# Last tile's Gram transpose split into halves with one copy moved to the Scalar engine, and a new order for the closing layer-2 products

A Trainium2 kernel in raw Bass, reviewed for correctness before it was run.

## The reference

~~~python
import numpy as np
import jax
import jax.numpy as jnp
def _softmax(x, axis=-1):
    return jax.nn.softmax(x, axis=axis)
def _gelu(x):
    return jax.nn.gelu(x, approximate=True)
def _silu(x):
    return jax.nn.silu(x)
def _sigmoid(x):
    return jax.nn.sigmoid(x)
def _layernorm(x, axis=-1, eps=1e-05):
    m = jnp.mean(x, axis=axis, keepdims=True)
    v = jnp.var(x, axis=axis, keepdims=True)
    return (x - m) / jnp.sqrt(v + eps)
def _scatter_add(tgt, idx, src, axis=0):
    return tgt.at[idx].add(src)
def _segment_sum(src, seg, n):
    return jax.ops.segment_sum(src, seg, n)
kernel_name = 'mk_dlrm_tower_d1_rec_r8_55f27a'
def setup_inputs(seed: int=0):
    np.random.seed(seed)
    _w = jnp.asarray
    def _rec_inputs():
        import jax
        import jax.numpy as jnp
        _tk = jax.random.key(seed)
        ids = jnp.stack([jax.random.randint(jax.random.fold_in(_tk, 200 + f), (2048,), 0, v, jnp.int32) for f, v in enumerate([1000, 1000, 12500, 1000, 1250, 125000, 1250, 12500, 1000, 1250, 12500, 1000, 12500, 1000, 1250, 1000, 1250, 12500, 1000, 12500, 1000, 1250, 12500, 1250, 1000, 1000])], axis=1)
        tbl_0 = 0.05 * jax.random.normal(jax.random.fold_in(_tk, 500 + 0), (1000, 128), jnp.float32)
        tbl_1 = 0.05 * jax.random.normal(jax.random.fold_in(_tk, 500 + 1), (1000, 128), jnp.float32)
        tbl_2 = 0.05 * jax.random.normal(jax.random.fold_in(_tk, 500 + 2), (12500, 128), jnp.float32)
        tbl_3 = 0.05 * jax.random.normal(jax.random.fold_in(_tk, 500 + 3), (1000, 128), jnp.float32)
        tbl_4 = 0.05 * jax.random.normal(jax.random.fold_in(_tk, 500 + 4), (1250, 128), jnp.float32)
        tbl_5 = 0.05 * jax.random.normal(jax.random.fold_in(_tk, 500 + 5), (125000, 128), jnp.float32)
        tbl_6 = 0.05 * jax.random.normal(jax.random.fold_in(_tk, 500 + 6), (1250, 128), jnp.float32)
        tbl_7 = 0.05 * jax.random.normal(jax.random.fold_in(_tk, 500 + 7), (12500, 128), jnp.float32)
        tbl_8 = 0.05 * jax.random.normal(jax.random.fold_in(_tk, 500 + 8), (1000, 128), jnp.float32)
        tbl_9 = 0.05 * jax.random.normal(jax.random.fold_in(_tk, 500 + 9), (1250, 128), jnp.float32)
        tbl_10 = 0.05 * jax.random.normal(jax.random.fold_in(_tk, 500 + 10), (12500, 128), jnp.float32)
        tbl_11 = 0.05 * jax.random.normal(jax.random.fold_in(_tk, 500 + 11), (1000, 128), jnp.float32)
        tbl_12 = 0.05 * jax.random.normal(jax.random.fold_in(_tk, 500 + 12), (12500, 128), jnp.float32)
        tbl_13 = 0.05 * jax.random.normal(jax.random.fold_in(_tk, 500 + 13), (1000, 128), jnp.float32)
        tbl_14 = 0.05 * jax.random.normal(jax.random.fold_in(_tk, 500 + 14), (1250, 128), jnp.float32)
        tbl_15 = 0.05 * jax.random.normal(jax.random.fold_in(_tk, 500 + 15), (1000, 128), jnp.float32)
        tbl_16 = 0.05 * jax.random.normal(jax.random.fold_in(_tk, 500 + 16), (1250, 128), jnp.float32)
        tbl_17 = 0.05 * jax.random.normal(jax.random.fold_in(_tk, 500 + 17), (12500, 128), jnp.float32)
        tbl_18 = 0.05 * jax.random.normal(jax.random.fold_in(_tk, 500 + 18), (1000, 128), jnp.float32)
        tbl_19 = 0.05 * jax.random.normal(jax.random.fold_in(_tk, 500 + 19), (12500, 128), jnp.float32)
        tbl_20 = 0.05 * jax.random.normal(jax.random.fold_in(_tk, 500 + 20), (1000, 128), jnp.float32)
        tbl_21 = 0.05 * jax.random.normal(jax.random.fold_in(_tk, 500 + 21), (1250, 128), jnp.float32)
        tbl_22 = 0.05 * jax.random.normal(jax.random.fold_in(_tk, 500 + 22), (12500, 128), jnp.float32)
        tbl_23 = 0.05 * jax.random.normal(jax.random.fold_in(_tk, 500 + 23), (1250, 128), jnp.float32)
        tbl_24 = 0.05 * jax.random.normal(jax.random.fold_in(_tk, 500 + 24), (1000, 128), jnp.float32)
        tbl_25 = 0.05 * jax.random.normal(jax.random.fold_in(_tk, 500 + 25), (1000, 128), jnp.float32)
        _rk = jax.random.fold_in(_tk, 7)
        r_dense_proj = -0.000520686 + 1.00062 * jax.random.normal(jax.random.fold_in(_rk, 101), (2048, 128), jnp.float32)
        W_top1 = 0.0405887 * jax.random.normal(jax.random.fold_in(_tk, 801), (607, 512), jnp.float32)
        W_top2 = 0.0441942 * jax.random.normal(jax.random.fold_in(_tk, 802), (512, 256), jnp.float32)
        W_top3 = 0.0625 * jax.random.normal(jax.random.fold_in(_tk, 803), (256, 1), jnp.float32)
        b_top1 = jnp.zeros((512,), jnp.float32)
        b_top2 = jnp.zeros((256,), jnp.float32)
        return (r_dense_proj, ids, tbl_0, tbl_1, tbl_2, tbl_3, tbl_4, tbl_5, tbl_6, tbl_7, tbl_8, tbl_9, tbl_10, tbl_11, tbl_12, tbl_13, tbl_14, tbl_15, tbl_16, tbl_17, tbl_18, tbl_19, tbl_20, tbl_21, tbl_22, tbl_23, tbl_24, tbl_25, W_top1, b_top1, W_top2, b_top2, W_top3)
    r_dense_proj, ids, tbl_0, tbl_1, tbl_2, tbl_3, tbl_4, tbl_5, tbl_6, tbl_7, tbl_8, tbl_9, tbl_10, tbl_11, tbl_12, tbl_13, tbl_14, tbl_15, tbl_16, tbl_17, tbl_18, tbl_19, tbl_20, tbl_21, tbl_22, tbl_23, tbl_24, tbl_25, W_top1, b_top1, W_top2, b_top2, W_top3 = _rec_inputs()
    def _L0_rec_setup():
        import jax, jax.numpy as jnp
        import numpy as np
        key = jax.random.key(seed)
        k1, k2 = jax.random.split(key)
        B, N_SPARSE, D = (2048, 26, 128)
        dense_proj = jax.random.normal(k1, (B, D), dtype=jnp.float32)
        sparse_embs = jax.random.normal(k2, (B, N_SPARSE, D), dtype=jnp.float32)
        return {'dense_proj': dense_proj, 'sparse_embs': sparse_embs}
    _L0_rec_all = _L0_rec_setup()
    _L0_rec_in = {k: v for k, v in _L0_rec_all.items() if k in ()}
    del _L0_rec_all
    return {'r_dense_proj': r_dense_proj, 'ids': ids, 'tbl_0': tbl_0, 'tbl_1': tbl_1, 'tbl_2': tbl_2, 'tbl_3': tbl_3, 'tbl_4': tbl_4, 'tbl_5': tbl_5, 'tbl_6': tbl_6, 'tbl_7': tbl_7, 'tbl_8': tbl_8, 'tbl_9': tbl_9, 'tbl_10': tbl_10, 'tbl_11': tbl_11, 'tbl_12': tbl_12, 'tbl_13': tbl_13, 'tbl_14': tbl_14, 'tbl_15': tbl_15, 'tbl_16': tbl_16, 'tbl_17': tbl_17, 'tbl_18': tbl_18, 'tbl_19': tbl_19, 'tbl_20': tbl_20, 'tbl_21': tbl_21, 'tbl_22': tbl_22, 'tbl_23': tbl_23, 'tbl_24': tbl_24, 'tbl_25': tbl_25, 'W_top1': W_top1, 'b_top1': b_top1, 'W_top2': W_top2, 'b_top2': b_top2, 'W_top3': W_top3}
def reference(r_dense_proj, ids, tbl_0, tbl_1, tbl_2, tbl_3, tbl_4, tbl_5, tbl_6, tbl_7, tbl_8, tbl_9, tbl_10, tbl_11, tbl_12, tbl_13, tbl_14, tbl_15, tbl_16, tbl_17, tbl_18, tbl_19, tbl_20, tbl_21, tbl_22, tbl_23, tbl_24, tbl_25, W_top1, b_top1, W_top2, b_top2, W_top3):
    import jax
    import jax.numpy as jnp
    def _L0_rec_ref(dense_proj, sparse_embs):
        import jax, jax.numpy as jnp
        import numpy as np
        all_vecs = jnp.concatenate([dense_proj[:, None, :], sparse_embs], axis=1)
        n = all_vecs.shape[1]
        interactions = jnp.einsum('bnd,bmd->bnm', all_vecs, all_vecs)
        rows, cols = np.triu_indices(n, k=1)
        interact_flat = interactions[:, rows, cols]
        return jnp.concatenate([dense_proj, interact_flat], axis=1)
    e = jnp.stack([tbl_0[ids[:, 0]], tbl_1[ids[:, 1]], tbl_2[ids[:, 2]], tbl_3[ids[:, 3]], tbl_4[ids[:, 4]], tbl_5[ids[:, 5]], tbl_6[ids[:, 6]], tbl_7[ids[:, 7]], tbl_8[ids[:, 8]], tbl_9[ids[:, 9]], tbl_10[ids[:, 10]], tbl_11[ids[:, 11]], tbl_12[ids[:, 12]], tbl_13[ids[:, 13]], tbl_14[ids[:, 14]], tbl_15[ids[:, 15]], tbl_16[ids[:, 16]], tbl_17[ids[:, 17]], tbl_18[ids[:, 18]], tbl_19[ids[:, 19]], tbl_20[ids[:, 20]], tbl_21[ids[:, 21]], tbl_22[ids[:, 22]], tbl_23[ids[:, 23]], tbl_24[ids[:, 24]], tbl_25[ids[:, 25]]], axis=1)
    z = _L0_rec_ref(r_dense_proj, e)
    z = z.reshape(z.shape[0], -1)
    h = jnp.concatenate([z, r_dense_proj], axis=1)
    h = jnp.maximum(h @ W_top1 + b_top1, 0.0)
    h = jnp.maximum(h @ W_top2 + b_top2, 0.0)
    y = h @ W_top3
    return y
_drawn_inputs = setup_inputs
def setup_inputs(seed=0):
    import zlib
    import numpy as np
    out = dict(_drawn_inputs(seed))
    spreads = {'b_top1': (0.0, 0.1), 'b_top2': (0.0, 0.1)}
    factors = {}
    for name, (base, spread) in spreads.items():
        noise = np.random.default_rng([zlib.crc32(name.encode()), seed]).standard_normal(out[name].shape)
        drawn = base * np.exp(spread * noise) if base else spread * noise
        out[name] = jnp.asarray(drawn.astype(out[name].dtype))
    for name, factor in factors.items():
        out[name] = (out[name] * factor).astype(out[name].dtype)
    return out
~~~

## The kernel before

This version passed the check below.

~~~python
from contextlib import ExitStack
import numpy as np
import concourse.bass as bass
from concourse import mybir
F32 = mybir.dt.float32
F32R = mybir.dt.float32r
I32 = mybir.dt.int32
ACT = mybir.ActivationFunctionType
ALU = mybir.AluOpType
P = 128
D = 128
TABLES = 26
VECS = TABLES + 1
LOOKUPS = 8
LOOK_ROWS = 1000
LOOK_K = 125
LOOK_CH = LOOK_ROWS // LOOK_K
UNIT_CH = LOOK_CH // 2
RAWS = 4
SLOTS = 4
GATHERS = TABLES - LOOKUPS
ROWS = 1 + GATHERS
ROW = 28
HALF = ROW // 2
FOLD = HALF - 1
QUAD = 32
PAIRS = VECS * (VECS - 1) // 2
CHUNKS = 3
CHUNK = PAIRS // CHUNKS
GROUP = 4
GROUPS = -(-ROWS // GROUP)
DVE_GROUPS = (2,)
ACT_GROUPS = (0, 1, 3, 4)
PARTS = LOOKUPS // 2
GRAM_PARTS = tuple(QUAD * n // PARTS for n in range(PARTS + 1))
H1, H2 = 512, 256
def pair_rows(fields):
    vector = [0] + [1 + f for f in fields]
    rows = []
    for i in range(FOLD):
        for p in range(VECS):
            a, b = (p, i + HALF) if p < i + HALF else (i, p - FOLD)
            a, b = sorted((vector[a], vector[b]))
            rows.append(a * VECS - a * (a + 1) // 2 + b - a - 1)
    return np.array(rows)
def build(nc, dense, ids, look_ids, tables, look_tables, w1_dense, w1_pairs, b1, w2, b2, w3,
          fold_mask, identity, row_numbers, out):
    batch = dense.shape[0]
    tiles = batch // P
    pairs = tiles // 2
    assert tiles % 2 == 0 and pairs >= 3 and len(tables) == GATHERS and GROUPS == 5
    PAIR = 2 * P
    with ExitStack() as ctx:
        def sb(name, shape, dt=F32):
            return ctx.enter_context(nc.sbuf_tensor(name, shape, dt))
        def psum(name, shape):
            return ctx.enter_context(nc.psum_tensor(name, shape, F32))
        def sem(name):
            return ctx.enter_context(nc.semaphore(name))
        ids_sb = [sb(f"ids{j}", [P, GATHERS], I32) for j in range(2)]
        vecs = [sb(f"vecs{j}", [P, ROWS, D]) for j in range(2)]
        vecs_T = [sb(f"vecs_T{j}", [D, P, ROW]) for j in range(2)]
        raw = [sb(f"raw{k}", [P, LOOK_CH * D]) for k in range(RAWS)]
        look_hi = sb("look_hi", [LOOK_K, LOOKUPS, LOOK_CH, D], F32R)
        look_lo = sb("look_lo", [LOOK_K, LOOKUPS, LOOK_CH, D], F32R)
        assert LOOKUPS % 2 == 0 and LOOKUPS % SLOTS == 0
        STEP_IDS = LOOKUPS // 2
        step_ids = [sb(f"step_ids{a}", [P, STEP_IDS, PAIR], I32) for a in range(2)]
        onehot = sb("onehot", [LOOK_K, SLOTS, UNIT_CH, PAIR], F32R)
        looked = sb("looked", [D, LOOKUPS, PAIR])
        row_no = sb("row_no", [P, LOOK_CH])
        gram_rows = sb("gram_rows", [P, 2, FOLD, QUAD])
        pair_rows_sb = sb("pair_rows_sb", [P, PAIRS])
        dense_hi, dense_lo = sb("dense_hi", [D, PAIR], F32R), sb("dense_lo", [D, PAIR], F32R)
        pairs_hi, pairs_lo = sb("pairs_hi", [P, CHUNKS, PAIR], F32R), sb("pairs_lo", [P, CHUNKS, PAIR], F32R)
        h1_hi, h1_lo = sb("h1_hi", [P, H1 // P, PAIR], F32R), sb("h1_lo", [P, H1 // P, PAIR], F32R)
        h2_T = raw[0][:, 0:H2 // P * PAIR].rearrange("p (c b) -> p c b", c=H2 // P)
        y_row = raw[1][0:1, 0:PAIR]
        w1_hi, w1_lo = sb("w1_hi", [P, 1 + CHUNKS, H1], F32R), sb("w1_lo", [P, 1 + CHUNKS, H1], F32R)
        w2_hi, w2_lo = sb("w2_hi", [P, H1 // P, H2], F32R), sb("w2_lo", [P, H1 // P, H2], F32R)
        b2_sb = sb("b2_sb", [P, H2 // P])
        w3_sb = sb("w3_sb", [P, H2 // P])
        ident = sb("ident", [P, P])
        mask = sb("mask", [P, FOLD, FOLD], I32)
        vec_dve = psum("vec_dve", [P, GROUP, P])
        vec_act = [psum(f"vec_act{j}", [P, GROUP, P]) for j in range(2)]
        gram = psum("gram", [P, QUAD, QUAD])
        small = psum("small", [P, 512])
        hid1 = psum("hid1", [P, 2, PAIR])
        look_bank = psum("look_ps", [D, 512])
        look_ps = look_bank[:, 0:PAIR]
        pairs_ps = small[:, 0:CHUNKS * P].rearrange("p (c b) -> p c b", c=CHUNKS)
        hid2 = small[:, :].rearrange("p (c b) -> p c b", c=H2 // P)
        y_ps = small[0:1, 0:PAIR]
        hid1_bank = hid1[:, :, :].rearrange("p o b -> p (o b)")
        pairs_end = [bank[:, 0:CHUNKS * P].rearrange("p (c b) -> p c b", c=CHUNKS) for bank in (look_bank, hid1_bank)]
        gram_banks = gram[:, :, :].rearrange("p g n -> p (g n)")
        vec_banks = [bank[:, :, :].rearrange("p v b -> p (v b)") for bank in (*vec_act, vec_dve)]
        hid1_end = [look_bank[:, 0:PAIR], gram_banks[:, 0:PAIR], gram_banks[:, 512:512 + PAIR], vec_banks[0][:, 0:PAIR]]
        hid2_end = [small[:, 0:PAIR], vec_banks[1][:, 0:PAIR]]
        y_end = vec_banks[2][0:1, 0:PAIR]
        W1_DENSE, W1_PAIRS01, W1_PAIRS2, W2 = range(LOOKUPS, LOOKUPS + 4)
        ITEMS = LOOKUPS + 4
        def parts(n):
            if n < LOOKUPS:
                return look_hi[:, n, :, :], look_lo[:, n, :, :]
            return {W1_DENSE: (w1_hi[:, 0:1, :], w1_lo[:, 0:1, :]),
                    W1_PAIRS01: (w1_hi[0:CHUNK, 1:3, :], w1_lo[0:CHUNK, 1:3, :]),
                    W1_PAIRS2: (w1_hi[0:CHUNK + 1, 3:4, :], w1_lo[0:CHUNK + 1, 3:4, :]),
                    W2: (w2_hi[:, :, :], w2_lo[:, :, :])}[n]
        def raw_as(n, k, chunks, width):
            return raw[n % RAWS][0:k, 0:chunks * width].rearrange("p (c n) -> p c n", c=chunks)
        def raw_part(n):
            return raw_as(n, *parts(n)[0].shape)
        ids_in = [sem(f"ids_in{j}") for j in range(2)]
        dense_in = [sem(f"dense_in{j}") for j in range(2)]
        gathered = [sem(f"gathered{j}") for j in range(2)]
        gathered_end = [sem(f"gathered_end{q}") for q in range(GROUPS)]
        step_ids_in = [sem(f"step_ids_in{a}") for a in range(2)]
        item_in = [sem(f"item_in{n}") for n in range(ITEMS)]
        item_high, item_split = sem("item_high"), sem("item_split")
        onehot_made, onehot_used, looked_up, merged = sem("onehot_made"), sem("onehot_used"), sem("looked_up"), sem("merged")
        gather_begun, fold_begun = sem("gather_begun"), sem("fold_begun")
        ident_in, weights_in, mask_in, row_no_in = sem("ident_in"), sem("weights_in"), sem("mask_in"), sem("row_no_in")
        dve_set, w1d_summed = sem("dve_set"), sem("w1d_summed")
        turned_dve, turned_act = sem("turned_dve"), sem("turned_act")
        copied_dve, copied_act = sem("copied_dve"), sem("copied_act")
        dense_high, dense_split = sem("dense_high"), sem("dense_split")
        gram_ready, gram_turned = sem("gram_ready"), sem("gram_turned")
        half_copied, folded = sem("half_copied"), sem("folded")
        pairs_ready, pairs_high, pairs_split = sem("pairs_ready"), sem("pairs_high"), sem("pairs_split")
        h1_ready, h1_high, h1_split = sem("h1_ready"), sem("h1_high"), sem("h1_split")
        h2_ready, h2_copied = sem("h2_ready"), sem("h2_copied")
        y_ready, y_copied, y_out = sem("y_ready"), sem("y_copied"), sem("y_out")
        def at(n):
            return bass.ds(n * P, P)
        def positive(n):
            return not isinstance(n, int) or n > 0
        FIRST_TURN = 4
        def units(a):
            return [(i, (a * LOOKUPS + i) // 2, (a * LOOKUPS + i) % 2) for i in range(LOOKUPS)]
        with nc.Block() as block:
            @block.sync
            def _(sp):
                def load_ids(t, j, n):
                    if positive(n):
                        sp.wait_ge(gathered[j], 16 * GATHERS * n)
                    sp.dma_start(ids_sb[j][:, :], ids[at(t), :]).then_inc(ids_in[j], 16)
                def load_dense(t, j):
                    if positive(t - 1):
                        sp.wait_ge(turned_act, len(ACT_GROUPS) * (t - 1))
                    sp.dma_start(vecs[j][:, 0, :], dense[at(t), :]).then_inc(dense_in[j], 16)
                def load_step(s, a, pair):
                    if positive(s - 1):
                        sp.wait_ge(onehot_made, LOOKUPS * (s - 1))
                    first = a * LOOKUPS // 2
                    src = look_ids[first:first + STEP_IDS, bass.ds(pair * PAIR, PAIR)]
                    sp.dma_start(step_ids[a][:, :, :],
                                 src.unsqueeze(0).broadcast_to([P, STEP_IDS, PAIR])).then_inc(step_ids_in[a], 16)
                def load_item(n, dst, src):
                    if n >= RAWS:
                        sp.wait_ge(item_split, n - RAWS + 1)
                    sp.dma_start(dst, src).then_inc(item_in[n], 16)
                def load_table(f):
                    load_item(f, raw_part(f), look_tables[f].rearrange("(p c) d -> p c d", c=LOOK_CH))
                load_ids(0, 0, 0)
                sp.dma_start(row_no[:, :], row_numbers).then_inc(row_no_in, 16)
                load_step(0, 0, 0)
                load_table(0)
                load_ids(1, 1, 0)
                sp.dma_start(ident[:, :], identity).then_inc(ident_in, 16)
                load_table(1)
                load_dense(0, 0)
                load_table(2)
                load_step(1, 1, 0)
                load_dense(1, 1)
                load_table(3)
                sp.dma_start(mask[:, :, :].rearrange("p i q -> p (i q)"), fold_mask).then_inc(mask_in, 16)
                sp.dma_start(b2_sb[:, :], b2).then_inc(weights_in, 16)
                sp.dma_start(w3_sb[:, :], w3).then_inc(weights_in, 16)
                for f in range(4, LOOKUPS):
                    load_table(f)
                load_item(W1_DENSE, raw_as(W1_DENSE, D, 2, H1), w1_dense.rearrange("(c k) n -> k c n", k=D))
                load_ids(2, 0, 1)
                load_step(2, 0, 1)
                load_item(W1_PAIRS01, raw_part(W1_PAIRS01),
                          w1_pairs[0:2 * CHUNK, :].rearrange("(c k) n -> k c n", k=CHUNK))
                load_dense(2, 0)
                load_item(W1_PAIRS2, raw_as(W1_PAIRS2, CHUNK, 1, H1)[:, 0, :], w1_pairs[2 * CHUNK:3 * CHUNK, :])
                load_item(W1_PAIRS2, raw_part(W1_PAIRS2)[CHUNK:CHUNK + 1, 0, :], b1)
                load_ids(3, 1, 1)
                load_step(3, 1, 1)
                load_item(W2, raw_part(W2), w2.rearrange("(c k) n -> k c n", k=P))
                load_dense(3, 1)
                with sp.Fori(2, pairs) as r:
                    load_ids(2 * r, 0, r)
                    load_step(2 * r, 0, r)
                    load_dense(2 * r, 0)
                    load_ids(2 * r + 1, 1, r)
                    load_step(2 * r + 1, 1, r)
                    load_dense(2 * r + 1, 1)
                sp.wait_ge(y_out, 16 * pairs)
            @block.gpsimd
            def _(pool):
                def gather(t, j, n, by_group=False):
                    if positive(t - 1):
                        pool.wait_ge(turned_act, len(ACT_GROUPS) * (t - 1))
                    pool.wait_ge(ids_in[j], 16 * n)
                    pool.sem_inc(gather_begun, 1)
                    for k in range(GATHERS):
                        nc.gpsimd.indirect_dma_start(
                            out=vecs[j][:, 1 + k, :], out_offset=None, in_=tables[k],
                            in_offset=bass.IndirectOffsetOnAxis(ap=ids_sb[j][:, k:k + 1], axis=0),
                        ).then_inc(gathered_end[(1 + k) // GROUP] if by_group else gathered[j], 16)
                gather(0, 0, 1)
                gather(1, 1, 1)
                with pool.Fori(1, pairs - 1) as r:
                    gather(2 * r, 0, r + 1)
                    gather(2 * r + 1, 1, r + 1)
                gather(tiles - 2, 0, pairs)
                gather(tiles - 1, 1, pairs, by_group=True)
            @block.tensor
            def _(pe):
                def turn_group(t, j, q):
                    if q in DVE_GROUPS:
                        n = len(DVE_GROUPS) * t + DVE_GROUPS.index(q)
                        bank, ready, copied, free = vec_dve, turned_dve, copied_dve, n
                    else:
                        k = ACT_GROUPS.index(q)
                        n = len(ACT_GROUPS) * t + k
                        bank, ready, copied, free = vec_act[k % 2], turned_act, copied_act, n - 1
                    if positive(free):
                        pe.wait_ge(copied, free)
                    for v in range(q * GROUP, min(ROWS, (q + 1) * GROUP)):
                        last = nc.tensor.transpose(bank[:, v - q * GROUP, :], vecs[j][:, v, :], ident[:, :])
                    last.then_inc(ready, 1)
                def look_up(s, a, pair, i):
                    _, f, half = units(a)[i]
                    if isinstance(pair, int) and pair == 0 and half == 0:
                        pe.wait_ge(item_split, f + 1)
                    pe.wait_ge(onehot_made, LOOKUPS * s + i + 1)
                    if half == 0 and positive(LOOKUPS * pair + f):
                        pe.wait_ge(looked_up, LOOKUPS * pair + f)
                    for c in range(UNIT_CH):
                        ch = half * UNIT_CH + c
                        nc.tensor.matmul(look_ps, look_hi[:, f, ch, :], onehot[:, i % SLOTS, c, :],
                                         start=ch == 0, stop=False)
                        last = nc.tensor.matmul(look_ps, look_lo[:, f, ch, :], onehot[:, i % SLOTS, c, :],
                                                start=False, stop=ch == LOOK_CH - 1)
                    last.then_inc(onehot_used, 1)
                def pairs_out(t, after=None, bank=pairs_ps):
                    pe.wait_ge(folded, t + 1)
                    if positive(t):
                        pe.wait_ge(pairs_split, t)
                    if after is not None:
                        pe.wait_ge(y_copied, after)
                    for c in range(CHUNKS):
                        last = nc.tensor.transpose(
                            bank[0:CHUNK, c, :],
                            pair_rows_sb[:, c * CHUNK:(c + 1) * CHUNK], ident[:, :])
                    last.then_inc(pairs_ready, 1)
                def product_parts(bank, w_hi, w_lo, x_hi, x_lo, k, k_lo, start, stop):
                    nc.tensor.matmul(bank, w_lo[0:k], x_hi[0:k], start=start, stop=False)
                    nc.tensor.matmul(bank, w_hi[0:k_lo], x_lo[0:k_lo], start=False, stop=False)
                    return nc.tensor.matmul(bank, w_hi[0:k], x_hi[0:k], start=False, stop=stop)
                def layer1_operands(o):
                    cols = slice(o * P, (o + 1) * P)
                    operands = [(w1_hi[:, 0, cols], w1_lo[:, 0, cols], dense_hi[:, :], dense_lo[:, :], D, D)]
                    for c in range(CHUNKS):
                        k = CHUNK + (c == CHUNKS - 1)
                        operands.append((w1_hi[:, 1 + c, cols], w1_lo[:, 1 + c, cols],
                                         pairs_hi[:, c, :], pairs_lo[:, c, :], k, CHUNK))
                    return operands
                def layer2_operand(o, c):
                    cols = slice(o * P, (o + 1) * P)
                    return w2_hi[:, c, cols], w2_lo[:, c, cols], h1_hi[:, c, :], h1_lo[:, c, :], P, P
                def layer1(m, half):
                    if half == 0:
                        pe.wait_ge(pairs_split, 2 * m + 2)
                        pe.wait_ge(dense_split, 2 * m + 2)
                    if positive(2 * m + half):
                        pe.wait_ge(h1_split, 2 * m + half)
                    for o in range(2):
                        for c, operand in enumerate(layer1_operands(2 * half + o)):
                            last = product_parts(hid1[:, o, :], *operand, start=c == 0, stop=c == CHUNKS)
                    last.then_inc(h1_ready, 1)
                def layer2_begin(m, t):
                    pe.wait_ge(h1_split, 2 * m + 1)
                    pe.wait_ge(pairs_split, t)
                    for c in range(H1 // P // 2):
                        product_parts(hid2[:, 0, :], *layer2_operand(0, c), start=c == 0, stop=False)
                def layer2_end(m):
                    pe.wait_ge(h1_split, 2 * m + 2)
                    for o in range(H2 // P):
                        for c in range(H1 // P // 2 if o == 0 else 0, H1 // P):
                            last = product_parts(hid2[:, o, :], *layer2_operand(o, c),
                                                 start=c == 0, stop=c == H1 // P - 1)
                    last.then_inc(h2_ready, 1)
                def layer2(m, t):
                    layer2_begin(m, t)
                    layer2_end(m)
                def layer3(m):
                    pe.wait_ge(h2_copied, m + 1)
                    for c in range(H2 // P):
                        last = nc.tensor.matmul(y_ps, w3_sb[:, c:c + 1], h2_T[:, c, :],
                                                start=c == 0, stop=c == H2 // P - 1)
                    last.then_inc(y_ready, 1)
                def gram_part(j, part):
                    for g in range(GRAM_PARTS[part], GRAM_PARTS[part + 1]):
                        for s in range(P // QUAD):
                            v = vecs_T[j][:, s * QUAD + g, :]
                            last = nc.tensor.matmul(
                                gram[s * QUAD:s * QUAD + VECS, g, 0:2 * FOLD], v[:, 0:VECS],
                                v.rearrange("d (h n) -> d h n", h=2)[:, :, 0:FOLD], start=True, stop=True)
                    return last
                def turn_rows(t, j, pair):
                    pe.wait_ge(dense_in[j], 16 * (pair + 1))
                    pe.wait_ge(gathered[j], 16 * GATHERS * (pair + 1))
                    for q in range(GROUPS):
                        turn_group(t, j, q)
                def wait_for_vecs(t):
                    pe.wait_ge(copied_dve, len(DVE_GROUPS) * (t + 1))
                    pe.wait_ge(copied_act, len(ACT_GROUPS) * (t + 1))
                    pe.wait_ge(merged, t + 1)
                    if positive(t):
                        pe.wait_ge(gram_turned, t)
                def tile(t, j, pair, first=False, mlp=True, look=True):
                    def unit(i):
                        if look:
                            look_up(t + 2, j, pair + 1, i)
                    if not first:
                        turn_rows(t, j, pair)
                        pairs_out(t - 1, after=pair - 1 if j == 0 and positive(pair - 1) else None)
                    unit(0)
                    unit(1)
                    if not look:
                        wait_for_vecs(t)
                        for part in range(PARTS):
                            last = gram_part(j, part)
                        last.then_inc(gram_ready, 1)
                        layer1(pair - 1, 0)
                        return
                    if mlp and j == 0:
                        layer1(pair - 1, 0)
                    if mlp and j == 1:
                        layer2(pair - 1, t)
                    wait_for_vecs(t)
                    gram_part(j, 0)
                    unit(2)
                    if mlp and j == 0:
                        layer1(pair - 1, 1)
                    if mlp and j == 1:
                        layer3(pair - 1)
                    unit(3)
                    for part in range(1, PARTS):
                        last = gram_part(j, part)
                        if part < PARTS - 1:
                            unit(2 * part + 2)
                            unit(2 * part + 3)
                    last.then_inc(gram_ready, 1)
                pe.wait_ge(ident_in, 16)
                pe.wait_ge(dve_set, 3)
                for i in range(LOOKUPS):
                    look_up(0, 0, 0, i)
                for i in range(LOOKUPS):
                    if i == FIRST_TURN:
                        turn_rows(0, 0, 0)
                    look_up(1, 1, 0, i)
                tile(0, 0, 0, first=True, mlp=False)
                tile(1, 1, 0, mlp=False)
                pe.wait_ge(item_split, ITEMS)
                pe.wait_ge(weights_in, 2 * 16)
                with pe.Fori(1, pairs - 1) as r:
                    tile(2 * r, 0, r)
                    tile(2 * r + 1, 1, r)
                tile(tiles - 2, 0, pairs - 1, look=False)
                last = tiles - 1
                pe.wait_ge(dense_in[1], 16 * pairs)
                for q in range(GROUPS):
                    if q == 3:
                        pairs_out(last - 1, bank=pairs_end[0])
                        layer1(pairs - 2, 1)
                    first, end = max(1, q * GROUP), min(ROWS, (q + 1) * GROUP)
                    pe.wait_ge(gathered_end[q], 16 * (end - first))
                    turn_group(last, 1, q)
                layer2_begin(pairs - 2, last - 1)
                wait_for_vecs(last)
                for part in range(PARTS):
                    end = gram_part(1, part)
                end.then_inc(gram_ready, 1)
                layer2_end(pairs - 2)
                pairs_out(last, bank=pairs_end[1])
                pe.wait_ge(dense_split, tiles)
                pe.wait_ge(gram_turned, tiles)
                pe.wait_ge(pairs_split, last)
                end_ops = [layer1_operands(o) for o in range(H1 // P)]
                for o in range(H1 // P):
                    product_parts(hid1_end[o], *end_ops[o][0], start=True, stop=False)
                layer3(pairs - 2)
                pe.wait_ge(pairs_split, tiles)
                for o in range(H1 // P):
                    for c in range(1, 1 + CHUNKS):
                        end = product_parts(hid1_end[o], *end_ops[o][c], start=False, stop=c == CHUNKS)
                    end.then_inc(h1_ready, 1)
                pe.wait_ge(y_copied, pairs - 1)
                for c in range(H1 // P):
                    pe.wait_ge(h1_split, 2 * (pairs - 1) + c + 1)
                    for o in range(H2 // P):
                        end = product_parts(hid2_end[o], *layer2_operand(o, c), start=c == 0, stop=c == H1 // P - 1)
                        if c == H1 // P - 1:
                            end.then_inc(h2_ready, 1)
                for c in range(H2 // P):
                    pe.wait_ge(h2_copied, pairs - 1 + c + 1)
                    end = nc.tensor.matmul(y_end, w3_sb[:, c:c + 1], h2_T[:, c, :],
                                           start=c == 0, stop=c == H2 // P - 1)
                end.then_inc(y_ready, 1)
            def copy_group(engine_copy, bank, j, q):
                lo, hi = q * GROUP, min(ROWS, (q + 1) * GROUP)
                return engine_copy(vecs_T[j][:, :, lo:hi].rearrange("d b v -> d v b"), bank[:, 0:hi - lo, :])
            @block.vector
            def _(dve):
                def turn(t):
                    dve.wait_ge(gram_ready, t + 1)
                    nc.vector.transpose(gram_rows[:, :, :, :].rearrange("p h n m -> p (h n m)"),
                                        gram[:, :, 0:2 * FOLD].rearrange("p g n -> p n g")).then_inc(gram_turned, 1)
                    block_ip = pair_rows_sb[:, :].rearrange("p (i m) -> p i m", i=FOLD)
                    dve.wait_ge(gram_turned, t + 1)
                    if positive(t):
                        dve.wait_ge(pairs_ready, t)
                    nc.vector.tensor_copy(block_ip, gram_rows[:, 1, :, 0:VECS]).then_inc(half_copied, 1)
                    dve.wait_ge(half_copied, t + 1)
                    dve.sem_inc(fold_begun, 1)
                    nc.vector.copy_predicated(block_ip[:, :, HALF:VECS], mask[:, :, :],
                                              gram_rows[:, 0, :, 1:HALF]).then_inc(folded, 1)
                def copy(t, j, k):
                    dve.wait_ge(turned_dve, len(DVE_GROUPS) * t + k + 1)
                    copy_group(nc.vector.tensor_copy, vec_dve, j, DVE_GROUPS[k]).then_inc(copied_dve, 1)
                def make_unit(s, a, i, f, half):
                    if positive(LOOKUPS * s + i + 1 - SLOTS):
                        dve.wait_ge(onehot_used, LOOKUPS * s + i + 1 - SLOTS)
                    for c in range(UNIT_CH):
                        ch = half * UNIT_CH + c
                        last = nc.vector.tensor_scalar(
                            onehot[:, i % SLOTS, c, :], step_ids[a][0:LOOK_K, f - a * LOOKUPS // 2, :],
                            row_no[0:LOOK_K, ch:ch + 1], None, ALU.is_equal)
                    last.then_inc(onehot_made, 1)
                def take_low(n):
                    dve.wait_ge(item_high, n + 1)
                    hi, lo = parts(n)
                    nc.vector.tensor_tensor(lo, raw_part(n), hi.bitcast(F32), ALU.subtract).then_inc(item_split, 1)
                def pairs_low(t, j, bank=pairs_ps):
                    dve.wait_ge(pairs_high, t + 1)
                    at_t = slice(j * P, (j + 1) * P)
                    nc.vector.tensor_tensor(pairs_lo[0:CHUNK, :, at_t], bank[0:CHUNK, :, :],
                                            pairs_hi[0:CHUNK, :, at_t].bitcast(F32), ALU.subtract).then_inc(pairs_split, 1)
                def dense_low(t, j):
                    dve.wait_ge(dense_high, t + 1)
                    at_t = slice(j * P, (j + 1) * P)
                    nc.vector.tensor_tensor(dense_lo[:, at_t], vecs_T[j][:, :, 0],
                                            dense_hi[:, at_t].bitcast(F32), ALU.subtract).then_inc(dense_split, 1)
                def h1_low(m, half):
                    dve.wait_ge(h1_high, 2 * m + half + 1)
                    outs = slice(2 * half, 2 * half + 2)
                    nc.vector.scalar_tensor_tensor(out=h1_lo[:, outs, :], in0=hid1[:, :, :], scalar=0.0,
                                                   in1=h1_hi[:, outs, :].bitcast(F32), op0=ALU.max,
                                                   op1=ALU.subtract).then_inc(h1_split, 1)
                def tile(t, j, pair, first=False, mlp=True, look=True, items=()):
                    made = units(j)
                    def unit(i):
                        if look:
                            make_unit(t + 2, j, *made[i])
                    if look:
                        dve.wait_ge(step_ids_in[j], 16 * (pair + 2))
                    unit(0)
                    unit(1)
                    if not first:
                        turn(t - 1)
                        copy(t, j, 0)
                        pairs_low(t - 1, 1 - j)
                    unit(2)
                    if j == 1:
                        dense_low(t - 1, 0)
                        dense_low(t, 1)
                    if mlp and j == 0 and look:
                        h1_low(pair - 1, 0)
                    unit(3)
                    unit(4)
                    if mlp and j == 0 and look:
                        h1_low(pair - 1, 1)
                    for i in range(5, LOOKUPS):
                        unit(i)
                    for n in items:
                        take_low(n)
                nc.vector.memset(gram[:, 0:16, :], 0.0).then_inc(dve_set, 1)
                nc.vector.memset(gram[:, 16:32, :], 0.0).then_inc(dve_set, 1)
                nc.vector.memset(pairs_hi[96:P, CHUNKS - 1, :].bitcast(F32), 1.0).then_inc(dve_set, 1)
                dve.wait_ge(row_no_in, 16)
                for s in range(2):
                    dve.wait_ge(step_ids_in[s], 16)
                    for i, f, half in units(s):
                        if s == 1 and i == FIRST_TURN + 2:
                            copy(0, 0, 0)
                        make_unit(s, s, i, f, half)
                        if half == 1:
                            take_low(f)
                dve.wait_ge(item_in[W1_DENSE], 16)
                both = raw_as(W1_DENSE, D, 2, H1)
                nc.vector.tensor_tensor(both[:, 0, :], both[:, 0, :], both[:, 1, :], ALU.add).then_inc(w1d_summed, 1)
                tile(0, 0, 0, first=True, mlp=False, items=(W1_DENSE, W1_PAIRS01))
                dve.wait_ge(mask_in, 16)
                tile(1, 1, 0, mlp=False, items=(W1_PAIRS2, W2))
                with dve.Fori(1, pairs - 1) as r:
                    tile(2 * r, 0, r)
                    tile(2 * r + 1, 1, r)
                tile(tiles - 2, 0, pairs - 1, look=False)
                last = tiles - 1
                turn(last - 1)
                h1_low(pairs - 2, 0)
                copy(last, 1, 0)
                h1_low(pairs - 2, 1)
                pairs_low(last - 1, 0, pairs_end[0])
                dense_low(last - 1, 0)
                dense_low(last, 1)
                turn(last)
                pairs_low(last, 1, pairs_end[1])
                for o in range(H1 // P):
                    dve.wait_ge(h1_high, 2 * (pairs - 1) + o + 1)
                    nc.vector.scalar_tensor_tensor(out=h1_lo[:, o, :], in0=hid1_end[o], scalar=0.0,
                                                   in1=h1_hi[:, o, :].bitcast(F32), op0=ALU.max,
                                                   op1=ALU.subtract).then_inc(h1_split, 1)
            @block.scalar
            def _(act):
                def copy(t, j, k):
                    bank = vec_act[k % 2]
                    act.wait_ge(turned_act, len(ACT_GROUPS) * t + k + 1)
                    if k == 0 and positive(t - 1):
                        act.wait_ge(dense_split, t - 1)
                    copy_group(nc.scalar.copy, bank, j, ACT_GROUPS[k]).then_inc(copied_act, 1)
                def dense_to_high(t, j, copied):
                    act.wait_ge(copied_act, copied)
                    nc.scalar.copy(dense_hi[:, j * P:(j + 1) * P], vecs_T[j][:, :, 0]).then_inc(dense_high, 1)
                def pairs_to_high(t, j, bank=pairs_ps):
                    act.wait_ge(pairs_ready, t + 1)
                    nc.scalar.copy(pairs_hi[0:CHUNK, :, j * P:(j + 1) * P], bank[0:CHUNK, :, :]).then_inc(pairs_high, 1)
                def relu1(m, half):
                    act.wait_ge(h1_ready, 2 * m + half + 1)
                    nc.scalar.activation(h1_hi[:, 2 * half:2 * half + 2, :], hid1[:, :, :], ACT.Relu).then_inc(h1_high, 1)
                def relu2(m):
                    act.wait_ge(h2_ready, m + 1)
                    nc.scalar.activation(h2_T[:, 0, :], hid2[:, 0, :], ACT.Relu, bias=b2_sb[:, 0:1])
                    nc.scalar.activation(h2_T[:, 1, :], hid2[:, 1, :], ACT.Relu,
                                         bias=b2_sb[:, 1:2]).then_inc(h2_copied, 1)
                def result(m, bank=y_ps):
                    act.wait_ge(y_ready, m + 1)
                    if positive(m):
                        act.wait_ge(y_out, 16 * m)
                    nc.scalar.copy(y_row, bank).then_inc(y_copied, 1)
                    act.wait_ge(y_copied, m + 1)
                    act.dma_start(out[0:1, bass.ds(m * PAIR, PAIR)], y_row).then_inc(y_out, 16)
                def take_looked(s, a, pair, i):
                    _, f, half = units(a)[i]
                    if half == 1:
                        if f == 0 and positive(pair):
                            act.wait_ge(merged, 2 * pair)
                        act.wait_ge(onehot_used, LOOKUPS * s + i + 1)
                        nc.scalar.copy(looked[:, f, :], look_ps).then_inc(looked_up, 1)
                def merge(t, j, pair):
                    act.wait_ge(looked_up, LOOKUPS * (pair + 1))
                    nc.scalar.copy(vecs_T[j][:, :, ROWS:VECS].rearrange("d b v -> d v b"),
                                   looked[:, :, j * P:(j + 1) * P]).then_inc(merged, 1)
                def copies(t, j):
                    for k in range(len(ACT_GROUPS)):
                        copy(t, j, k)
                def dense_pair(pair):
                    dense_to_high(2 * pair, 0, len(ACT_GROUPS) * 2 * pair + 1)
                    dense_to_high(2 * pair + 1, 1, len(ACT_GROUPS) * (2 * pair + 1) + 1)
                def tile(t, j, pair, first=False, mlp=True, look=True, items=()):
                    def unit(i):
                        if look:
                            take_looked(t + 2, j, pair + 1, i)
                    if j == 0:
                        merge(t, 0, pair)
                    if not first:
                        copies(t, j)
                        pairs_to_high(t - 1, 1 - j)
                    unit(0)
                    if j == 0:
                        merge(t + 1, 1, pair)
                        unit(1)
                        if mlp:
                            relu1(pair - 1, 0)
                    else:
                        unit(1)
                        dense_pair(pair)
                        if mlp:
                            relu2(pair - 1)
                    unit(2)
                    if mlp and j == 0 and look:
                        relu1(pair - 1, 1)
                    if mlp and j == 1:
                        result(pair - 1)
                    unit(3)
                    for n in items:
                        take_high(n)
                    for i in range(4, LOOKUPS):
                        unit(i)
                def take_high(n):
                    act.wait_ge(item_in[n], 16 * (2 if n == W1_PAIRS2 else 1))
                    nc.scalar.copy(parts(n)[0], raw_part(n)).then_inc(item_high, 1)
                ahead = LOOKUPS // 2
                for k in range(ahead):
                    take_high(k)
                for s in range(2):
                    for i, f, half in units(s):
                        if s == 1 and i == FIRST_TURN:
                            copies(0, 0)
                        take_looked(s, s, 0, i)
                        if half == 1 and f + ahead < LOOKUPS:
                            take_high(f + ahead)
                act.wait_ge(w1d_summed, 1)
                tile(0, 0, 0, first=True, mlp=False, items=(W1_DENSE, W1_PAIRS01))
                act.wait_ge(dve_set, 3)
                act.wait_ge(weights_in, 2 * 16)
                tile(1, 1, 0, mlp=False, items=(W1_PAIRS2, W2))
                with act.Fori(1, pairs - 1) as r:
                    tile(2 * r, 0, r)
                    tile(2 * r + 1, 1, r)
                tile(tiles - 2, 0, pairs - 1, look=False)
                last = tiles - 1
                copy(last, 1, 0)
                copy(last, 1, 1)
                relu1(pairs - 2, 1)
                copy(last, 1, 2)
                copy(last, 1, 3)
                pairs_to_high(last - 1, 0, pairs_end[0])
                dense_pair(pairs - 1)
                relu2(pairs - 2)
                pairs_to_high(last, 1, pairs_end[1])
                result(pairs - 2)
                for o in range(H1 // P):
                    act.wait_ge(h1_ready, 2 * (pairs - 1) + o + 1)
                    nc.scalar.activation(h1_hi[:, o, :], hid1_end[o], ACT.Relu).then_inc(h1_high, 1)
                for o in range(H2 // P):
                    act.wait_ge(h2_ready, pairs - 1 + o + 1)
                    nc.scalar.activation(h2_T[:, o, :], hid2_end[o], ACT.Relu, bias=b2_sb[:, o:o + 1]).then_inc(h2_copied, 1)
                result(pairs - 1, y_end)
def kernel(**inputs):
    import concourse.bacc as bacc
    from concourse.bass_utils import run_bass_kernel_spmd
    nc = bacc.Bacc("TRN2", target_bir_lowering=False, num_devices=1)
    w1 = np.asarray(inputs["W_top1"])
    dense = np.ascontiguousarray(inputs["r_dense_proj"])
    ids = np.asarray(inputs["ids"])
    small = [f for f in range(TABLES) if inputs[f"tbl_{f}"].shape[0] == LOOK_ROWS][:LOOKUPS]
    large = [f for f in range(TABLES) if f not in small]
    arrays = {
        "dense": dense,
        "ids": np.ascontiguousarray(ids[:, large]),
        "look_ids": np.ascontiguousarray(ids[:, small].T),
        "w1_dense": np.ascontiguousarray(np.concatenate([w1[0:D], w1[D + PAIRS:]], axis=0)),
        "w1_pairs": np.ascontiguousarray(w1[D:D + PAIRS][pair_rows(large + small)]),
        "b1": np.ascontiguousarray(np.asarray(inputs["b_top1"]).reshape(1, H1)),
        "w2": np.ascontiguousarray(inputs["W_top2"]),
        "b2": np.ascontiguousarray(np.asarray(inputs["b_top2"]).reshape(H2 // P, P).T),
        "w3": np.ascontiguousarray(np.asarray(inputs["W_top3"]).reshape(H2 // P, P).T),
        "fold_mask": np.ascontiguousarray(np.broadcast_to(
            np.triu(np.ones((FOLD, FOLD), np.int32)).reshape(1, -1), (P, FOLD * FOLD))),
        "identity": np.eye(P, dtype=np.float32),
        "row_numbers": np.arange(P * LOOK_CH, dtype=np.float32).reshape(P, LOOK_CH),
    }
    for f in range(TABLES):
        arrays[f"tbl_{f}"] = np.ascontiguousarray(inputs[f"tbl_{f}"])
    ap = {name: nc.dram_tensor(name, a.shape, mybir.dt.from_np(a.dtype), kind="ExternalInput").ap()
          for name, a in arrays.items()}
    out = nc.dram_tensor("y", (1, dense.shape[0]), F32, kind="ExternalOutput").ap()
    build(nc, ap["dense"], ap["ids"], ap["look_ids"], [ap[f"tbl_{f}"] for f in large],
          [ap[f"tbl_{f}"] for f in small], ap["w1_dense"], ap["w1_pairs"], ap["b1"], ap["w2"], ap["b2"],
          ap["w3"], ap["fold_mask"], ap["identity"], ap["row_numbers"], out)
    r = run_bass_kernel_spmd(nc, [arrays], core_ids=[0])
    return r.results[0]["y"].reshape(dense.shape[0], 1)
~~~

## The change

The change shortens the serial tail after the last tile's Gram products. The Vector engine transposes the second half of the Gram rows first, so that the Scalar engine can copy that half into `pair_rows_sb` while the Vector engine transposes the other half. The Vector engine then folds the first half in under the mask as before. In the closing layer 2, output block 0 finishes all four of its products before block 1 takes its last two, so the first ReLU of layer 2 can start sooner.

~~~diff
--- before.py
+++ after.py
@@ -70,8 +70,9 @@
         looked = sb("looked", [D, LOOKUPS, PAIR])
         row_no = sb("row_no", [P, LOOK_CH])
         gram_rows = sb("gram_rows", [P, 2, FOLD, QUAD])
         pair_rows_sb = sb("pair_rows_sb", [P, PAIRS])
+        block_ip = pair_rows_sb[:, :].rearrange("p (i m) -> p i m", i=FOLD)
         dense_hi, dense_lo = sb("dense_hi", [D, PAIR], F32R), sb("dense_lo", [D, PAIR], F32R)
         pairs_hi, pairs_lo = sb("pairs_hi", [P, CHUNKS, PAIR], F32R), sb("pairs_lo", [P, CHUNKS, PAIR], F32R)
         h1_hi, h1_lo = sb("h1_hi", [P, H1 // P, PAIR], F32R), sb("h1_lo", [P, H1 // P, PAIR], F32R)
         h2_T = raw[0][:, 0:H2 // P * PAIR].rearrange("p (c b) -> p c b", c=H2 // P)
@@ -126,9 +127,9 @@
         turned_dve, turned_act = sem("turned_dve"), sem("turned_act")
         copied_dve, copied_act = sem("copied_dve"), sem("copied_act")
         dense_high, dense_split = sem("dense_high"), sem("dense_split")
         gram_ready, gram_turned = sem("gram_ready"), sem("gram_turned")
-        half_copied, folded = sem("half_copied"), sem("folded")
+        half_turned, half_copied, folded = sem("half_turned"), sem("half_copied"), sem("folded")
         pairs_ready, pairs_high, pairs_split = sem("pairs_ready"), sem("pairs_high"), sem("pairs_split")
         h1_ready, h1_high, h1_split = sem("h1_ready"), sem("h1_high"), sem("h1_split")
         h2_ready, h2_copied = sem("h2_ready"), sem("h2_copied")
         y_ready, y_copied, y_out = sem("y_ready"), sem("y_copied"), sem("y_out")
@@ -402,14 +403,14 @@
                     for c in range(1, 1 + CHUNKS):
                         end = product_parts(hid1_end[o], *end_ops[o][c], start=False, stop=c == CHUNKS)
                     end.then_inc(h1_ready, 1)
                 pe.wait_ge(y_copied, pairs - 1)
-                for c in range(H1 // P):
-                    pe.wait_ge(h1_split, 2 * (pairs - 1) + c + 1)
-                    for o in range(H2 // P):
-                        end = product_parts(hid2_end[o], *layer2_operand(o, c), start=c == 0, stop=c == H1 // P - 1)
-                        if c == H1 // P - 1:
-                            end.then_inc(h2_ready, 1)
+                for c, o in ((0, 0), (0, 1), (1, 0), (1, 1), (2, 0), (3, 0), (2, 1), (3, 1)):
+                    if o == 0:
+                        pe.wait_ge(h1_split, 2 * (pairs - 1) + c + 1)
+                    end = product_parts(hid2_end[o], *layer2_operand(o, c), start=c == 0, stop=c == H1 // P - 1)
+                    if c == H1 // P - 1:
+                        end.then_inc(h2_ready, 1)
                 for c in range(H2 // P):
                     pe.wait_ge(h2_copied, pairs - 1 + c + 1)
                     end = nc.tensor.matmul(y_end, w3_sb[:, c:c + 1], h2_T[:, c, :],
                                            start=c == 0, stop=c == H2 // P - 1)
@@ -422,9 +423,8 @@
                 def turn(t):
                     dve.wait_ge(gram_ready, t + 1)
                     nc.vector.transpose(gram_rows[:, :, :, :].rearrange("p h n m -> p (h n m)"),
                                         gram[:, :, 0:2 * FOLD].rearrange("p g n -> p n g")).then_inc(gram_turned, 1)
-                    block_ip = pair_rows_sb[:, :].rearrange("p (i m) -> p i m", i=FOLD)
                     dve.wait_ge(gram_turned, t + 1)
                     if positive(t):
                         dve.wait_ge(pairs_ready, t)
                     nc.vector.tensor_copy(block_ip, gram_rows[:, 1, :, 0:VECS]).then_inc(half_copied, 1)
@@ -520,9 +520,19 @@
                 h1_low(pairs - 2, 1)
                 pairs_low(last - 1, 0, pairs_end[0])
                 dense_low(last - 1, 0)
                 dense_low(last, 1)
-                turn(last)
+                def turn_half(h):
+                    return nc.vector.transpose(gram_rows[:, h, :, :].rearrange("p n m -> p (n m)"),
+                                               gram[:, :, h * FOLD:(h + 1) * FOLD].rearrange("p g n -> p n g"))
+                dve.wait_ge(gram_ready, tiles)
+                turn_half(1).then_inc(half_turned, 1)
+                turn_half(0).then_inc(gram_turned, 1)
+                dve.wait_ge(gram_turned, tiles)
+                dve.wait_ge(half_copied, tiles)
+                dve.sem_inc(fold_begun, 1)
+                nc.vector.copy_predicated(block_ip[:, :, HALF:VECS], mask[:, :, :],
+                                          gram_rows[:, 0, :, 1:HALF]).then_inc(folded, 1)
                 pairs_low(last, 1, pairs_end[1])
                 for o in range(H1 // P):
                     dve.wait_ge(h1_high, 2 * (pairs - 1) + o + 1)
                     nc.vector.scalar_tensor_tensor(out=h1_lo[:, o, :], in0=hid1_end[o], scalar=0.0,
@@ -633,8 +643,11 @@
                 copy(last, 1, 2)
                 copy(last, 1, 3)
                 pairs_to_high(last - 1, 0, pairs_end[0])
                 dense_pair(pairs - 1)
+                act.wait_ge(half_turned, 1)
+                act.wait_ge(pairs_ready, last)
+                nc.scalar.copy(block_ip, gram_rows[:, 1, :, 0:VECS]).then_inc(half_copied, 1)
                 relu2(pairs - 2)
                 pairs_to_high(last, 1, pairs_end[1])
                 result(pairs - 2)
                 for o in range(H1 // P):
~~~

## The check

The check is the build for the chip, then a run in the instruction-level simulator with its race detector on. The run must end, and the outputs must be finite and agree with the reference within bounds. The ways it can end:

A. it passes
B. a data race: two accesses to the same memory (SBUF, PSUM or DRAM) that nothing orders, a PSUM bank conflict among them
C. a semaphore race: a wait that different increments can meet, or an increment or clear that is not ordered with a wait and can change what the wait sees
D. deadlock or hang: instructions wait on each other for ever, whether the build finds the cycle, the simulator stops, or the run times out
E. NaN or inf turns up in an output or on the way
F. wrong values: finite, but they differ from the reference by more than the check allows
G. a read of memory that was never written or still holds another tile's data, or an access out of bounds
H. the build refuses the kernel: no space, an operand or instruction that the hardware rules do not allow, or a check of the builder such as low-precision accumulation
I. the chip stops the program with an error

## The review, before the run

**Fold across two engines (least trusted place).** The last `turn(last)` used to run on the Vector engine alone. Its middle step, the copy into `block_ip`, now runs on the Scalar engine.

- `gram_rows[:, 1]` is written by `turn_half(1).then_inc(half_turned, 1)` and read by the Scalar copy after `act.wait_ge(half_turned, 1)`. There is one increment and one wait. `turn_half(0)` may run during that read, but it writes elements 0..415 of each partition while the copy reads from 416 on.
- `gram_rows` is reused from tile `last-1`. The old reader of half 1 is closed by the `half_copied` wait in `turn(last-1)`. The old reader of half 0 is `copy_predicated`, which raises `folded`. The PE waits for `folded` in `pairs_out(last - 1, ...)` at `q == 3`, before it raises `gram_ready` to `tiles`, and the Vector engine waits for that value.
- `pair_rows_sb` was last read by the transposes of `pairs_out(last-1)`, which bring `pairs_ready` to `last`. The Scalar engine waits for exactly that. The older Vector writes are ordered through `folded`, the PE and `pairs_ready`.
- `copy_predicated` writes columns 14..26 of `block_ip` after `dve.wait_ge(half_copied, tiles)`, so it follows the Scalar write. It reads half 0 after `gram_turned` reaches `tiles`. The PE's `folded` wait then covers both writers.

**`half_copied` with two incrementers.** Tiles 0..`last-1` give `tiles-1` Vector increments, and the Scalar copy gives the last one. That increment cannot meet an earlier wait. `turn(last-1)` passes its wait for `last` before `turn_half(1)` issues, and the Scalar copy starts only after `half_turned`. The order of increments is therefore fixed.

**Gram PSUM reuse.** `hid1_end[1]` and `hid1_end[2]` overwrite the Gram banks after `pe.wait_ge(gram_turned, tiles)`. That increment now sits on the second half-transpose. The first one precedes it in the same in-order Vector queue. The kernel already relies on this in `make_unit`, where only the last of four instructions increments. `gram_turned` still rises once per tile.

**Deadlock.** The Scalar engine now waits for `half_turned` before `relu2(pairs-2)`.

- `half_turned` needs `gram_ready == tiles`. On the PE this follows `layer2_begin`, all group copies and the last merge. The Scalar engine has issued its copies, merges, `relu1` and `pairs_to_high(last-1)` before the new wait.
- The Vector work ahead of it needs `pairs_high` and `dense_high`, both produced earlier on the Scalar engine.
- Nothing on that path needs `h2_copied`. `layer3(pairs-2)`, its first consumer here, comes after `pairs_out(last)`. The graph has no cycle.

**Layer-2 order.** Each block still sees c = 0, 1, 2, 3, with `start` at 0 and `stop` at 3. The waits at `o == 0` come before the `o == 1` use of the same c. `h2_ready` still rises for block 0, then block 1. The two accumulators are in different banks (`small` and `vec_banks[1]`), so interleaving cannot clear the other group's written bits. The early Scalar read of `small` overlaps PE writes to `vec_banks[1]` only.

**Shapes.** Each half is 13 blocks of 32: the input is `[P, 13, 32]` and the output is 416 contiguous columns, the same form as the old 26 blocks. The second half starts 13 fp32 elements in, so it is element-aligned. The Scalar copy has `[P, 13, 27]` on both sides and 13·27 = 351 = `PAIRS`, so the buffer is fully written.

**Uninitialised reads.** `gram` is zeroed at the start, so the unused rows stay finite.

**Build.** `block_ip` at the outer scope is the same view. One more semaphore leaves the total below the 256 on the core, of which some are reserved. Two waits ahead of a `sem_inc` already occur in `gather`.

**Numerics.** The moved step is an fp32 copy, and the per-bank summation order is unchanged.

Chances: A 92%, B 2.5%, C 2%, D 1%, E 0.3%, F 0.7%, G 0.5%, H 0.9%, I 0.1%.

Forecast: A.

## The result

The version passed the check.

## Which parts matter

Each of these was run through the same check:

- the change without its part at lines 406 to 411 (from `for c in range(H1 // P):`) of the kernel before: passed the check
- the change without its part at lines 524 to 524 (from `turn(last)`) of the kernel before: deadlocked ("DeadlockException: Deadlock detected! / simulate(): machine quiescent with 45 timeline(s) still parked — deadlock: /   core 0 I-2248: parked on DeviceAcquire { device: Engine { engine: PE, component: WAIT_STAGE }, role: OTHER, parts: DeviceParts { mask: 65535, mode: 0 } }")

## Why

With a batch of 2048 there are 16 tiles and 8 pairs, so `last` is 15. The change rests on one handoff across engines and one reordering. One run shows that the handoff does not need the reordering: without the layer-2 order the version passed. Without the Vector half of the handoff it deadlocked.

**The handoff needs its producing half.** In the deadlocked run the Scalar code still has, after `dense_pair(pairs - 1)` and before `relu2(pairs - 2)`, `act.wait_ge(half_turned, 1)`. The only increment of `half_turned` is on `turn_half(1)`, which that run lacks. It runs the old `turn(last)` after `dense_low(last, 1)`, which never touches that semaphore.

So the Scalar engine stops for want of a producer; no cycle is needed. By reading, the Vector engine then folds alone and the PE passes `pairs_out(last, ...)`. The PE stops in `layer3(pairs - 2)`, which needs `h2_copied` at 7, and that comes from the Scalar engine's `relu2`. The Vector engine stops in `pairs_low(last, ...)` for want of `pairs_high`. The printed message names a wait stage of the PE, which fits, but nothing printed ties I-2248 to a line of the code.

**Source half.** The Scalar copy reads `gram_rows[:, 1]` after `half_turned`, while `turn_half(0)` writes the other 416 elements. Had the increment been on `turn_half(0)` and that call issued first, the copy would have read half 1 unordered with its writer (not run).

**Destination.** Tile 14's transposes read `pair_rows_sb` and bring `pairs_ready` to 15. The Scalar engine already waits for 15 in `pairs_to_high(last - 1, 0, pairs_end[0])`, so `act.wait_ge(pairs_ready, last)` repeats an order that holds. `dve.wait_ge(half_copied, tiles)` then puts the predicated write after the Scalar write. Without it, two engines would write columns 14 to 26 unordered (not run).

**Mixed increments of `half_copied`.** Fifteen come from the Vector engine and the sixteenth from the Scalar engine. `turn(last-1)` waits for 15 before `turn_half(1)` can issue, and the Scalar copy follows that, so no wait can be met by the wrong increment.

**Place in Scalar order.** Had the copy stood after `pairs_to_high(last, 1, pairs_end[1])`, that call would wait for `pairs_ready` 16 from `pairs_out(last)` on the PE. The PE would wait for `folded`, and the Vector engine for the copy still to come: a true cycle (not run).

**Gram banks.** The PE reuses them after `pe.wait_ge(gram_turned, tiles)`. That increment is on the second half-transpose. The first is ordered by semaphores too: the PE has already waited in `pairs_out(last, ...)` for `folded` at 16, which follows `half_copied` at 16, the Scalar copy and its wait for `half_turned`.

**Layer 2.** Each block keeps c = 0 to 3 in order, and the wait for each c stands at its `o == 0` product. The old order also interleaved the blocks, and both orders passed. This needs separate banks: `hid2_end` uses `small` and `vec_banks[1]`. With the steady-state `hid2`, both blocks lie in `small`, and the second `start` would clear the first block's written bits, so its next product would overwrite instead of add. The Trainium skill's PSUM page states that rule (this slip was not run).

**Not settled.** No run removes the Scalar copy, any single wait or the `block_ip` hoist alone. Nothing shown gives a time, so the gain is unmeasured.

## On a chip

No chip run is shown. The reuse of the Gram banks need not rest on Vector queue order: before it, the PE has waited for `folded` at 16, which follows the Scalar copy and so `half_turned`, the increment on the first half-transpose itself. Whether the tail is faster on a chip rests on nothing shown.

## The review in hindsight

The forecast was right. The deciding step was to follow the fold across both engines and count each semaphore: "There is one increment and one wait" for `half_turned`, and fifteen Vector increments plus one Scalar increment for `half_copied`. The run without the Vector half confirms that count from the other side, since it leaves the wait with no increment.

The deadlock paragraph also checked the right thing, that nothing before the new Scalar wait or on its supply path needs the `h2_copied` increment of `relu2(pairs - 2)`. The layer-2 paragraph tied safety to separate banks, which is the fact that matters, and the run without that part shows the order is not needed for correctness.

Two details went unnoticed. The review credits `act.wait_ge(pairs_ready, last)` with protecting `pair_rows_sb`, although `pairs_to_high(last - 1, ...)` has already waited for the same value on the same engine. It also rests the first half-transpose's Gram reads on Vector queue order, although the chain through `half_turned`, `half_copied` and `folded` orders them before the PE's reuse as well. Neither affects the forecast.

## What to carry to other kernels

When one step of a serial chain moves to another engine, count every new semaphore's increments and waits as a pair: the run with the producing half left out hung on a wait that nothing could meet. Look also at where the new wait stands in the receiving engine's order, and list what the engines that feed it still need from that engine. When accumulation groups are interleaved, check that groups open together have separate PSUM banks or quadrants, because a `start` clears written bits over the whole bank in the quadrants it touches (the Trainium skill's PSUM page).
